# A change to a kernel

A Trainium2 kernel in raw Bass. Each change is traced through the code before it is run; then its result is given, and at the end why.

## The inputs

From the reference program:

~~~python
kernel_name = 'mk_macaron_d2_jaxref_r8_6e0142'
~~~

The reference program's inputs, by name, type and shape:

~~~text
L0_attn_x: float32 [8, 256, 128]
L0_attn_ln_gamma: float32 [128]
L0_attn_ln_beta: float32 [128]
L0_attn_w_qkv: float32 [128, 3072]
L0_attn_w_out: float32 [1024, 128]
L0_attn_b_out: float32 [128]
L0_ffn_ew: float32 [6, 3]
L0_ffn_act_w: float32 [6]
L0_ffn_We: float32 [20, 128, 128]
L0_ffn_be: float32 [20, 128]
L0_ffn_Wq: float32 [6, 128, 128]
L0_ffn_Wk: float32 [6, 128, 128]
L0_ffn_Wv: float32 [6, 128, 128]
L0_ffn_Wo: float32 [6, 128, 128]
L0_ffn_ln_g: float32 [128]
L0_ffn_ln_b: float32 [128]
L1_attn_in_proj_w: float32 [512, 128]
L1_attn_conv1d_w: float32 [256, 1, 4]
L1_attn_conv1d_bias: float32 [256]
L1_attn_x_proj_w: float32 [96, 256]
L1_attn_dt_proj_w: float32 [256, 64]
L1_attn_dt_proj_b: float32 [256]
L1_attn_A_log: float32 [256, 16]
L1_attn_D: float32 [256]
L1_attn_conv1db_w: float32 [256, 1, 4]
L1_attn_conv1db_bias: float32 [256]
L1_attn_x_projb_w: float32 [96, 256]
L1_attn_dt_projb_w: float32 [256, 64]
L1_attn_dt_projb_b: float32 [256]
L1_attn_A_b_log: float32 [256, 16]
L1_attn_D_b: float32 [256]
L1_attn_out_proj_w: float32 [128, 256]
L1_attn_fft_conv_w: float32 [512, 512, 5]
L1_attn_fft_conv_b: float32 [512]
L1_ffn_gate_w: float32 [128, 8]
L1_ffn_w1: float32 [8, 128, 64]
L1_ffn_w2: float32 [8, 64, 128]
L1_ffn_w3: float32 [8, 128, 64]
~~~

## The kernel

This version passes the check below. Parts that the changes do not touch are left out, as marked.

~~~python
from contextlib import ExitStack
import numpy as np
import concourse.bass as bass
from concourse import mybir
F32 = mybir.dt.float32
ALU = mybir.AluOpType
ACT = mybir.ActivationFunctionType
AX = mybir.AxisListType
P = 128
D = 128
B, N = 8, 256
TOK = B * N
TT = TOK // P
NODES = 6
HEADS, DH = 8, 16
SLOT = 32
GROUP = P // SLOT
NG = HEADS // GROUP
SUMROW = DH
LN_EPS = 1e-5
FFN_EPS = 1e-6
def node_sources(c):
    nsrc = min(c + 1, 5)
    first = c - nsrc
    edge = sum(min(i + 1, 5) for i in range(c))
    return (c, first + 1, first + nsrc // 2 + 1), (edge + nsrc - 1, edge, edge + nsrc // 2)
class Kernel:
    def __init__(self, nc, d, ctx):
        self.nc, self.d, self.ctx, self.sems = nc, d, ctx, {}
        self.x = self.sb("x", [P, TT, D])
        self.xT = self.sb("xT", [P, TOK])
        self.ident = self.sb("ident", [P, P])
        self.eps = self.sb("eps", [P, 1])
        self.eps6 = self.sb("eps6", [P, 1])
    def sb(self, name, shape, ctx=None, dt=F32):
        return (ctx or self.ctx).enter_context(self.nc.sbuf_tensor(f"sb_{name}", shape, dt))
    def psum(self, name, shape, ctx, dt=F32):
# ... lines 38 to 41 left out
    def sem(self, name, ctx):
        if id(ctx) not in self.sems:
            self.sems[id(ctx)] = []
            ctx.callback(self.clear, id(ctx))
        self.sems[id(ctx)].append(self.nc.alloc_semaphore(name=name))
        return self.sems[id(ctx)][-1]
def load_phase(k, gb):
    nc = k.nc
    with ExitStack() as ctx:
        loaded = k.sem("loaded", ctx)
        block = ctx.enter_context(nc.Block())
        @block.sync
        def _(sp):
            sp.dma_start(k.x[:, :, :], k.d["x"]).then_inc(loaded, 16)
            sp.dma_start(k.ident[:, :], k.d["ident"]).then_inc(loaded, 16)
            sp.dma_start(gb[:, :], k.d["at_gb"]).then_inc(loaded, 16)
            sp.wait_ge(loaded, 48)
        @block.vector
        def _(dve):
            nc.vector.memset(k.eps[:, :], LN_EPS)
            nc.vector.memset(k.eps6[:, :], FFN_EPS)
def norm_phase(k, tag, times=1, affine=None):
    nc = k.nc
    with ExitStack() as ctx:
# ... lines 66 to 78 left out
        block = ctx.enter_context(nc.Block())
        @block.vector
        def _(dve):
            for r in range(times):
                src = k.x if r == 0 else y
                if r:
                    dve.wait_ge(y_done, TT * r)
                with dve.Fori(0, TT) as t:
                    nc.vector.bn_stats(stats[:, bass.ds(t, 1), :], src[:, bass.ds(t, 1), :]).then_inc(stats_done, 1)
# ... lines 88 to 93 left out
                nc.vector.reciprocal(rs[:, :], sd[:, :]).then_inc(rs_done, 1)
                dve.wait_ge(mv_done, TT * (r + 1))
                dve.wait_ge(rs_done, r + 1)
                for t in range(TT):
                    nc.vector.tensor_scalar(y[:, t, :], src[:, t, :], mv[:, t, 0:1], rs[:, t:t + 1],
                                            ALU.subtract, ALU.mult).then_inc(y_done, 1)
        @block.tensor
        def _(pe):
            for g in range(TT // 4):
                pe.wait_ge(y_done, TT * (times - 1) + 4 * (g + 1))
                for i in range(4):
                    last = nc.tensor.transpose(tp[:, g, i * P:(i + 1) * P], y[:, 4 * g + i, :], k.ident[:, :])
                last.then_inc(tp_done, 1)
        @block.scalar
        def _(act):
            for r in range(times):
                act.wait_ge(mv_done, TT * (r + 1))
                nc.scalar.activation(sd[:, :], mv[:, :, 1], ACT.Sqrt, bias=k.eps[:, :]).then_inc(sd_done, 1)
            for g in range(TT // 4):
                act.wait_ge(tp_done, g + 1)
                dst = k.xT[:, g * 512:(g + 1) * 512]
                if affine:
                    nc.scalar.activation(dst, tp[:, g, :], ACT.Identity, scale=affine[0], bias=affine[1]).then_inc(xT_done, 1)
                else:
                    nc.scalar.activation(dst, tp[:, g, :], ACT.Copy).then_inc(xT_done, 1)
BF16 = mybir.dt.bfloat16
RUNS = (3, 2, 1)
ROWS = sum(RUNS) * DH
MAXROWS = 3 * HEADS
class FfnWeights:
    def __init__(self, k, ctx):
        self.wq = k.sb("ffn_wq", [P, NODES, D], ctx)
        self.wk = k.sb("ffn_wk", [P, NODES, D], ctx)
        self.wv = k.sb("ffn_wv", [P, NODES, D], ctx)
        self.we = k.sb("ffn_we", [P, NODES, D], ctx)
        self.wo = k.sb("ffn_wo", [P, NODES, D], ctx)
        self.bq = k.sb("ffn_bq", [P, NODES], ctx)
        self.bk = k.sb("ffn_bk", [P, NODES], ctx)
        self.bo = k.sb("ffn_bo", [P, NODES], ctx)
        self.identb = k.sb("ffn_identb", [P, P], ctx, BF16)
        self.hot = k.sb("ffn_hot", [P, HEADS], ctx)
def ffn_prepare(k, w):
    nc, d = k.nc, k.d
    with ExitStack() as ctx:
        weT = k.sb("prep_weT", [P, 3, NODES, D], ctx)
        wq = k.sb("prep_wq", [P, NODES, D], ctx)
        wk = k.sb("prep_wk", [P, NODES, D], ctx)
        wv = k.sb("prep_wv", [P, NODES, D], ctx)
        wo = k.sb("prep_wo", [P, NODES, D], ctx)
        we = k.sb("prep_we", [P, NODES, D], ctx)
# ... lines 144 to 148 left out
        bvo = k.sb("prep_bvo", [P, NODES], ctx)
        beq = k.sb("prep_beq", [P, NODES], ctx)
# ... lines 151 to 159 left out
        block = ctx.enter_context(nc.Block())
        loads = [(weT, "weT"), (wq, "wq"), (wk, "wk"), (wv, "wv"), (wo, "wo"), (we, "weq"),
                 (be, "be"), (ew, "ew"), (aw, "aw"), (w.hot, "hot")]
        @block.sync
        def _(sp):
            for t, n in loads:
                sp.dma_start(t[tuple([slice(None)] * len(t.shape))], d[n]).then_inc(loaded, 16)
        @block.tensor
        def _(pe):
            pe.wait_ge(loaded, 16 * len(loads))
            for c in range(NODES):
                for i, t in enumerate((wq, wk, wv)):
                    last = nc.tensor.matmul(ps[:, c, i * D:(i + 1) * D], weT[:, i, c, :], t[:, c, :], start=True, stop=True)
                last.then_inc(products, 1)
            for c in range(NODES):
                for i, t in enumerate((wq, wk, wv)):
                    last = nc.tensor.matmul(ps[:, 6, 4 * c + i:4 * c + i + 1], t[:, c, :], be[:, i, c:c + 1], start=True, stop=True)
            last.then_inc(biases, 1)
            pe.wait_ge(bv_sb, 1)
            for c in range(NODES):
                last = nc.tensor.matmul(ps[:, 7, c:c + 1], wo[:, c, :], bv[:, c:c + 1], start=True, stop=True)
            last.then_inc(bvo_ps, 1)
        @block.vector
        def _(dve):
            dve.wait_ge(loaded, 16 * len(loads))
            nc.vector.tensor_scalar(ewq[:, :], ew[:, 0, :], float(DH) ** -0.5, None, ALU.mult).then_inc(scaled, 1)
            nc.vector.tensor_copy(w.identb[:, :], k.ident[:, :])
            dve.wait_ge(scaled, 1)
            for c in range(NODES):
                dve.wait_ge(products, c + 1)
                nc.vector.tensor_scalar(w.wq[:, c, :], ps[:, c, 0:D], ewq[:, c:c + 1], None, ALU.mult)
                nc.vector.tensor_scalar(w.wk[:, c, :], ps[:, c, D:2 * D], ew[:, 1, c:c + 1], None, ALU.mult)
                nc.vector.tensor_scalar(w.wv[:, c, :], ps[:, c, 2 * D:3 * D], ew[:, 2, c:c + 1], None, ALU.mult)
                nc.vector.tensor_scalar(w.we[:, c, :], we[:, c, :], ew[:, 0, c:c + 1], None, ALU.mult)
                nc.vector.tensor_scalar(w.wo[:, c, :], wo[:, c, :], aw[:, c:c + 1], None, ALU.mult)
            dve.wait_ge(biases, 1)
            pb = ps[:, 6, 0:4 * NODES].rearrange("p (c e) -> p c e", e=4)
            nc.vector.tensor_tensor(bv[:, :], pb[:, :, 2], ew[:, 2, :], ALU.mult).then_inc(bv_sb, 1)
            nc.vector.tensor_tensor(w.bq[:, :], pb[:, :, 0], ewq[:, :], ALU.mult)
            nc.vector.tensor_tensor(w.bk[:, :], pb[:, :, 1], ew[:, 1, :], ALU.mult)
            nc.vector.tensor_tensor(beq[:, :], be[:, 0, :], ew[:, 0, :], ALU.mult).then_inc(chain, 1)
            dve.wait_ge(bvo_ps, 1)
# ... lines 202 to 512 stand in the diff
    nc = k.nc
    with ExitStack() as ctx:
        y = k.sb(f"{tag}_y", [P, TT, D], ctx)
        gb = k.sb(f"{tag}_gb", [P, 2, D], ctx)
        stats = k.sb(f"{tag}_stats", [P, TT, 6], ctx)
        mv = k.sb(f"{tag}_mv", [P, TT, 2], ctx)
        sd = k.sb(f"{tag}_sd", [P, TT], ctx)
        rs = k.sb(f"{tag}_rs", [P, TT], ctx)
        loaded = k.sem(f"{tag}_gb_loaded", ctx)
        tok_ps = k.sem(f"{tag}_tok_ps", ctx)
        tok_sb = k.sem(f"{tag}_tok_sb", ctx)
        step_done = k.sem(f"{tag}_end_steps", ctx)
        sd_done = k.sem(f"{tag}_end_sd", ctx)
        block = ctx.enter_context(nc.Block())
        @block.sync
        def _(sp):
            sp.dma_start(gb[:, :, :], k.d["ln_gb"].partition_broadcast(P)).then_inc(loaded, 16)
        @block.tensor
        def _(pe):
            for t in range(TT):
                g, i = divmod(t, 4)
                flat = banks[g // 2][:, :, :].rearrange("p a n -> p (a n)")
                last = nc.tensor.transpose(flat[:, (g % 2) * 512 + i * P:(g % 2) * 512 + (i + 1) * P],
                                           node[:, t * P:(t + 1) * P], k.ident[:, :])
                if i == 3:
                    last.then_inc(tok_ps, 1)
        @block.scalar
        def _(act):
            for g in range(TT // 4):
                act.wait_ge(tok_ps, g + 1)
                flat = banks[g // 2][:, :, :].rearrange("p a n -> p (a n)")
                nc.scalar.activation(y[:, 4 * g:4 * g + 4, :].rearrange("p t d -> p (t d)"),
                                     flat[:, (g % 2) * 512:(g % 2 + 1) * 512], ACT.Copy).then_inc(tok_sb, 1)
            act.wait_ge(step_done, 2 * TT)
            nc.scalar.activation(sd[:, :], mv[:, :, 1], ACT.Sqrt, bias=k.eps6[:, :]).then_inc(sd_done, 1)
        @block.vector
        def _(dve):
# ... lines 550 to 560 left out
            chained(nc.vector.tensor_scalar(gb[:, :, :], gb[:, :, :], 0.5, None, ALU.mult), 2 * TT + 1)
            chained(nc.vector.tensor_tensor(y[:, :, :], y[:, :, :], mv[:, :, 0:1].broadcast_to([P, TT, D]), ALU.subtract),
                    2 * TT + 2)
            dve.wait_ge(sd_done, 1)
            chained(nc.vector.reciprocal(rs[:, :], sd[:, :]), 2 * TT + 3)
# ... lines 566 to 573 left out
HA, DA = 16, 64
PAIRS = HA // 2
VBUFS = 4
class Unit:
    def __init__(self, b, p):
        self.b, self.p, self.n = b, p, b * PAIRS + p
# ... lines 580 to 582 left out
        for back in range(4):
# ... lines 584 to 593 left out
    for late in range(1, 4):
        step(*([None] * late + [Unit(B - 1, PAIRS - 1 - i) for i in range(4 - late)]))
def attn_phase(k):
    nc, d = k.nc, k.d
    with ExitStack() as ctx:
        wqk = k.sb("at_wqk", [P, 4, HA * DA], ctx)
        wv = k.sb("at_wv", [P, HA * DA], ctx)
        wo = k.sb("at_wo", [P, PAIRS, D], ctx)
        rope = k.sb("at_rope", [P, 2, N], ctx)
        bo = k.sb("at_bo", [P, D], ctx)
# ... lines 604 to 608 left out
        mx = k.sb("at_mx", [P, 2, 4], ctx)
        nmx = k.sb("at_nmx", [P, 2, 4], ctx)
        rsum = k.sb("at_rsum", [P, 2, 4], ctx)
        rinv = k.sb("at_rinv", [P, 2, 4], ctx)
        pr = k.sb("at_pr", [P, 2, 4, N], ctx)
        pt = k.sb("at_pt", [P, 2, 2, N], ctx)
# ... lines 615 to 624 left out
        block = ctx.enter_context(nc.Block())
        loads = [(wqk, "wqk"), (wv, "wv1"), (wo, "wout"), (rope, "rope")]
        @block.sync
        def _(sp):
            for t, n in loads:
                sp.dma_start(t[tuple([slice(None)] * len(t.shape))], d[n]).then_inc(s["loaded"], 16)
            sp.dma_start(bo[:, :], d["b_out"].partition_broadcast(P)).then_inc(s["loaded"], 16)
        @block.tensor
        def _(pe):
            def step(f, m, t, u):
# ... lines 635 to 642 left out
                if f:
# ... lines 644 to 646 left out
                    elif f.n:
                        pe.wait_ge(s["v_sb"], f.n)
# ... lines 649 to 651 left out
                    last.then_inc(s["v_ps"], 1)
# ... lines 653 to 662 left out
                if t:
                    pe.wait_ge(s["pn_sb"], t.n + 1)
                    if not isinstance(t.n, int) or t.n:
                        pe.wait_ge(s["pt_sb"], 2 * t.n)
# ... lines 667 to 680 left out
                if t:
                    pe.wait_ge(s["pt_sb"], 2 * t.n + 2)
                    if f:
                        pe.wait_ge(s["v_sb"], f.n + 1)
# ... lines 685 to 693 left out
        def _(dve):
            def step(f, m, t, u):
                if t:
                    dve.wait_ge(s["pr_sb"], t.n + 1)
                    nc.vector.reciprocal(rinv[:, t.p % 2, :], rsum[:, t.p % 2, :]).then_inc(s["rinv_sb"], 1)
# ... lines 699 to 712 left out
                if m:
                    dve.wait_ge(s["sc_ps"], m.n + 1)
                    nc.vector.tensor_reduce(mx[:, m.p % 2, :], sc[:, :, :], AX.X, ALU.max).then_inc(s["mx_sb"], 1)
                    dve.wait_ge(s["mx_sb"], m.n + 1)
                    nc.vector.tensor_scalar(nmx[:, m.p % 2, :], mx[:, m.p % 2, :], -(float(DA) ** -0.5), None, ALU.mult)\
                        .then_inc(s["nmx_sb"], 1)
# ... lines 719 to 733 left out
            nc.vector.tensor_tensor(k.x[:, :, :], k.x[:, :, :],
                                    bo[:, :].rearrange("p (o d) -> p o d", o=1).broadcast_to([P, TT, D]), ALU.add)\
                .then_inc(s["bias"], 1)
            dve.wait_ge(s["bias"], 1)
            attn_schedule(dve, step)
        @block.gpsimd
        def _(pool):
            def step(f, m, t, u):
                if f:
                    if f.p == 0:
                        if not isinstance(f.b, int) or f.b:
                            pool.wait_ge(s["v_ps"], f.n)
# ... lines 746 to 750 left out
                    nc.gpsimd.tensor_tensor(q[:, f.p % 2, :], rot[:, 0, 0, :], rot[:, 1, 0, :], ALU.add).then_inc(s["q_sb"], 1)
# ... lines 752 to 754 left out
        def _(act):
            def step(f, m, t, u):
# ... lines 757 to 764 left out
                if m:
                    act.wait_ge(s["nmx_sb"], m.n + 1)
                    for i in range(4):
                        last = nc.scalar.activation(pr[:, m.p % 2, i, :], sc[:, i, :], ACT.Exp, scale=float(DA) ** -0.5,
                                                    bias=nmx[:, m.p % 2, i:i + 1], accum_out=rsum[:, m.p % 2, i:i + 1])
# ... lines 770 to 775 left out
def moe_phase(k, tag):
# ... lines 777 to 779 left out
    with ExitStack() as ctx:
# ... lines 781 to 785 left out
        mx = k.sb(f"{tag}_mx", [P, TT], ctx)
# ... lines 787 to 802 left out
        block = ctx.enter_context(nc.Block())
# ... lines 804 to 810 left out
        def later(t, n=0):
            return not isinstance(t, int) or t > n
        @block.sync
        def _(sp):
            for t, n in loads:
                sp.dma_start(t[tuple([slice(None)] * len(t.shape))], d[n]).then_inc(s["loaded"], 16)
        @block.tensor
        def _(pe):
# ... lines 819 to 841 left out
            def two(pair):
# ... lines 843 to 858 left out
        def _(pool):
# ... lines 860 to 869 left out
            def two(pair):
# ... lines 871 to 882 left out
        def _(act):
            act.wait_ge(s["chain"], 2)
            nc.scalar.activation(lg[:, :, :], lg[:, :, :], ACT.Exp).then_inc(s["exp_sb"], 1)
            def step(t, p):
                act.wait_ge(s["u_sb"], t + 1)
                nc.scalar.activation(u1[:, p, :], u1[:, p, :], ACT.Silu).then_inc(s["g_sb"], 1)
                act.wait_ge(s["tp_ps"], t + 1)
                nc.scalar.activation(hT[:, p, :, :], tp[p][:, :, :], ACT.Copy).then_inc(s["hT_sb"], 1)
            schedule(act, step)
        @block.vector
        def _(dve):
# ... lines 894 to 931 left out
            def two(pair):
# ... lines 933 to 943 left out
CH_I, STATE, DT_RANK, TAPS = 256, 16, 64, 4
# ... lines 945 to 950 left out
class Seq:
    def __init__(self, b, parity):
        self.b, self.parity = b, parity
# ... lines 954 to 963 left out
def mamba_phase(k):
    nc, d = k.nc, k.d
    with ExitStack() as ctx:
# ... lines 967 to 1023 left out
        block = ctx.enter_context(nc.Block())
# ... lines 1025 to 1035 left out
        def _(sp):
            for t, n in loads:
                sp.dma_start(t[tuple([slice(None)] * len(t.shape))], d[n]).then_inc(s["loaded"], 16)
        @block.tensor
        def _(pe):
# ... lines 1041 to 1169 left out
            def step(f, m, o):
                for slot in range(8):
                    if m:
                        spread(m, slot)
                        frequency(m, slot)
                    if o and slot == 0:
                        total(o, UNITS - 1)
                    if m and slot:
                        total(m, slot - 1)
                    if f:
                        project(f, slot)
                    if o and slot == OUT_SLOT:
                        project_out(o, f, m)
# ... lines 1183 to 1187 left out
        def _(act):
            def front(f, slot):
                if slot == 0:
                    act.wait_ge(s["x_ps"], f.b + 1)
                    since(act, "cv_sb", 2 * f.b)
                    for r in range(2):
                        src = w_bank[:, :, :] if r == 0 else w_bank[:, :, ::-1]
# ... lines 1195 to 1295 left out
        def _(dve):
            def front(f, slot):
                if slot == 1:
                    for r in range(2):
                        dve.wait_ge(s["xp_sb"], 2 * f.b + r + 1)
                        since(dve, "xc_sb", 2 * (f.b - 1) + r + 1)
                        for tap in range(TAPS):
                            for c in range(DC):
                                src = xp[:, r, c, tap:tap + N]
# ... lines 1305 to 1439 left out
        def _(pool):
# ... lines 1441 to 1457 left out
def store_phase(k):
    nc = k.nc
    with ExitStack() as ctx:
        stored = k.sem("stored", ctx)
        block = ctx.enter_context(nc.Block())
        @block.sync
        def _(sp):
            sp.dma_start(k.d["out"], k.x[:, :, :]).then_inc(stored, 16)
            sp.wait_ge(stored, 16)
# ... lines 1467 to 1492 left out
def layout(i):
# ... lines 1494 to 1497 left out
    we = a["L0_ffn_We"][edges]
# ... lines 1499 to 1503 left out
    half = DA // 2
# ... lines 1505 to 1517 left out
    for r, n in enumerate(("x_proj_w", "x_projb_w")):
        wt = m[n].T.reshape(DC, P, DT_RANK + 2 * STATE).transpose(1, 0, 2)
# ... lines 1520 to 1577 left out
~~~

## The check

Each version is built for the chip and then run in the instruction-level simulator with its race detector on. The run must end, and the outputs must be finite and agree with the reference within bounds. A version can fail by a data race, a semaphore race, a deadlock, NaN or inf, wrong values, a read of memory that it has not written, or a refusal by the build. The simulator fills memory that was never written with NaN and refuses most reads of bytes that still belong to an earlier tile.

## Change 1, to the kernel above

~~~diff
--- before.py
+++ after.py
@@ -202,311 +202,350 @@
             nc.vector.tensor_tensor(bvo[:, :], ps[:, 7, 0:NODES], aw[:, :], ALU.mult).then_inc(chain, 1)
             dve.wait_ge(chain, 2)
             nc.vector.tensor_tensor(w.bo[:, :], bvo[:, :], beq[:, :], ALU.add)
+ITEMS = NODES * B
+SCORE_LAG, MAX_LAG, EXP_LAG, SUM_LAG, OUT_LAG = 2, 3, 4, 5, 6
+STACKS = 5
 class Item:
-    def __init__(self, c, b, parity):
-        self.c, self.b, self.parity = c, b, parity
-        self.n = b + B * c
-    def later(self, n):
-        return not isinstance(self.n, int) or self.n >= n
-STAGES = 4
-def ffn_schedule(engine, step):
-    def items(c, b, parity):
-        out = []
-        for back in range(STAGES):
-            cc, bb = (c, b - back) if not isinstance(b, int) or b >= back else (c - 1, b - back + B)
-            out.append(Item(cc, bb, (parity + back) % 2) if 0 <= cc < NODES else None)
-        return out
-    for c in range(NODES):
-        for b in range(4):
-            step(*items(c, b, b % 2))
-        with engine.Fori(2, B // 2) as pair:
-            for p in range(2):
-                step(*[Item(c, pair * 2 + (p - back), (p + back) % 2) for back in range(STAGES)])
-    for late in range(1, STAGES):
-        step(*[None] * late, *[Item(NODES - 1, B - 1 - i, (1 + i) % 2) for i in range(STAGES - late)])
+    def __init__(self, n):
+        self.n = n
+        self.c, self.b = divmod(n, B)
+        self.two = n % 2
+def ffn_item(step, lag):
+    return Item(step - lag) if 0 <= step - lag < ITEMS else None
 def ffn_phase(k, w, tag):
     nc, d = k.nc, k.d
     with ExitStack() as ctx:
         nodes = [k.xT] + [k.sb(f"{tag}_node{c}", [P, TOK], ctx) for c in range(NODES)]
+        qf = k.sb(f"{tag}_qf", [P, 2, 2, N], ctx)
         parts = k.sb(f"{tag}_parts", [P, 2, 6, N], ctx, BF16)
         r1 = k.sb(f"{tag}_r1", [P, 2, N], ctx)
-        stack = k.sb(f"{tag}_stack", [P, 2, 2, HEADS, N], ctx, BF16)
+        stack = k.sb(f"{tag}_stack", [P, STACKS, 2, HEADS, N], ctx, BF16)
         scr = [nc.dram_tensor(f"{tag}_scr{i}", (6, P, N), BF16).ap() for i in range(2)]
-        vsrc = k.sb(f"{tag}_vsrc", [P, 2, N], ctx)
         v = k.sb(f"{tag}_v", [P, 2, 2, HEADS, SLOT], ctx)
-        mx = k.sb(f"{tag}_mx", [P, 2, HEADS], ctx)
+        mx = k.sb(f"{tag}_mx", [P, 2, 2, HEADS], ctx)
+        nmx = k.sb(f"{tag}_nmx", [P, 2, HEADS], ctx)
         mr = k.sb(f"{tag}_mr", [P, 2, HEADS], ctx)
         mp = k.sb(f"{tag}_mp", [P, 2, 3, HEADS], ctx, BF16)
+        mrow = k.sb(f"{tag}_mrow", [MAXROWS, 2, N], ctx, BF16)
         pt = k.sb(f"{tag}_pt", [P, 2, NG, 2, GROUP, N], ctx)
         cs = k.sb(f"{tag}_cs", [P, NG, N], ctx)
         rsum = k.sb(f"{tag}_rsum", [P, NG, 2, GROUP], ctx)
         cn = k.sb(f"{tag}_cn", [P, 2, NG, GROUP, DH], ctx)
         cf = k.sb(f"{tag}_cf", [P, N], ctx)
-        mrow = k.sb(f"{tag}_mrow", [P, N], ctx, BF16)
         s_bank = [k.psum(f"{tag}_s{i}", [P, GROUP // 2, N], ctx) for i in range(2)]
         t_bank = [k.psum(f"{tag}_t{i}", [P, GROUP, N], ctx) for i in range(2)]
         act_bank = k.psum(f"{tag}_a", [P, 512], ctx)
         mix_bank = k.psum(f"{tag}_d", [P, 512], ctx)
-        names = ["rows_set", "hot_set", "v_zero", "qk_ps", "p1_sb", "r1_sb", "p2_sb", "p3_sb", "scr_in", "stack0", "stack1",
-                 "vsrc_sb", "v_ps", "v_sb", "s_ps", "mx_sb", "m1_sb", "mr_sb", "m2_sb", "mp_sb", "m_ps", "mc_sb", "m_sb",
+        mrow_ps = act_bank[0:MAXROWS, N:N + N // 2].bitcast(BF16)
+        names = ["rows_set", "hot_set", "v_zero", "qk_ps", "qf_sb", "hi_sb", "r1_sb", "mid_sb", "lo_sb", "scr_in", "stack0", "stack1",
+                 "v_ps", "v_sb", "s_ps", "mx_sb", "nmx_sb", "m1_sb", "mr_sb", "m2_sb", "mp_sb", "m_ps", "mrow_sb", "m_in",
                  "st_ps", "pt_sb", "ctx_ps", "cs_sb", "ct_ps", "rsum_sb", "cn_sb", "cb_ps", "cf_sb", "out_ps", "node_sb"]
         s = {n: k.sem(f"{tag}_{n}", ctx) for n in names}
         graph = ExitStack()
         block = graph.enter_context(nc.Block())
-        def slice_of(t, item):
-            return t[:, item.b * N:(item.b + 1) * N] if isinstance(item.b, int) else t[:, bass.ds(item.b * N, N)]
-        def wait_inputs(eng, item):
-            if item.c:
-                eng.wait_ge(s["node_sb"], item.n - B + 1)
+        steps = range(ITEMS + OUT_LAG)
+        def tokens(t, item):
+            return t[:, item.b * N:(item.b + 1) * N]
         @block.sync
         def _(sp):
-            def step(f, a, m, t):
-                if not f:
-                    return
-                out = scr[f.parity]
-                here = 16 * (f.n + 1)
-                sp.wait_ge(s["p3_sb"], here)
-                sp.dma_start(out.rearrange("t p n -> p t n"), parts[:, f.parity, :, :]).then_inc(s["scr_in"], 16)
-                for g in range(NG):
-                    if f.later(2):
-                        sp.wait_ge(s["st_ps"], 4 * f.n - 6 + 2 * g)
-                    if g == 0:
-                        sp.wait_ge(s["scr_in"], here)
-                    row = 0
-                    for n in RUNS:
-                        src = bass.AP(out.tensor, g * GROUP * N,
-                                      [[HEADS * N, n * DH], [(6 - n) * P * N, 2], [N, GROUP], [1, N]])
-                        sp.dma_start(stack[row:row + n * DH, f.parity, :, g * GROUP:(g + 1) * GROUP, :], src)\
-                            .then_inc(s[f"stack{g}"], 16)
-                        row += n * DH
-            ffn_schedule(sp, step)
+            for step in steps:
+                f = ffn_item(step, 1)
+                if f:
+                    out = scr[f.two]
+                    sp.wait_ge(s["lo_sb"], f.n + 1)
+                    if f.n >= 2:
+                        sp.wait_ge(s["stack0"], 16 * len(RUNS) * (f.n - 1))
+                        sp.wait_ge(s["stack1"], 16 * len(RUNS) * (f.n - 1))
+                    sp.dma_start(out.rearrange("t p n -> p t n"), parts[:, f.two, :, :]).then_inc(s["scr_in"], 16)
+                    sp.wait_ge(s["scr_in"], 16 * (f.n + 1))
+                    for g in range(NG):
+                        if f.n >= STACKS:
+                            sp.wait_ge(s["st_ps"], 4 * (f.n - STACKS) + 2 * g + 2)
+                        row = 0
+                        for n in RUNS:
+                            src = bass.AP(out.tensor, g * GROUP * N,
+                                          [[HEADS * N, n * DH], [(6 - n) * P * N, 2], [N, GROUP], [1, N]])
+                            sp.dma_start(stack[row:row + n * DH, f.n % STACKS, :, g * GROUP:(g + 1) * GROUP, :], src)\
+                                .then_inc(s[f"stack{g}"], 16)
+                            row += n * DH
+                m = ffn_item(step, MAX_LAG)
+                if m:
+                    sp.wait_ge(s["mrow_sb"], m.n + 1)
+                    if m.n >= STACKS:
+                        sp.wait_ge(s["st_ps"], 4 * (m.n - STACKS) + 4)
+                    sp.dma_start(stack[ROWS:ROWS + MAXROWS, m.n % STACKS, 0, :, :],
+                                 mrow[:, m.two, :].rearrange("p (o n) -> p o n", o=1).broadcast_to([MAXROWS, HEADS, N]))\
+                        .then_inc(s["m_in"], 16)
         @block.tensor
         def _(pe):
             def scores(a, j):
                 g, half, pair = j // 4, j // 2 % 2, j % 2
                 if j % 4 == 0:
                     pe.wait_ge(s[f"stack{g}"], 16 * len(RUNS) * (a.n + 1))
-                if a.later(1) or j >= 2:
-                    pe.wait_ge(s["mx_sb"], a.n * 8 + (j - 1))
-                if a.later(1) and j == 0:
-                    pe.wait_ge(s["mc_sb"], a.n)
+                if a.n * 8 + j >= 2:
+                    pe.wait_ge(s["mx_sb"], a.n * 8 + j - 1)
                 for h in range(2):
                     last = nc.tensor.matmul(s_bank[j % 2][:, h, :],
-                                            stack[0:ROWS, a.parity, 0, g * GROUP + pair * 2 + h, half * P:(half + 1) * P],
-                                            stack[0:ROWS, a.parity, 1, g * GROUP + pair * 2 + h, :], start=True, stop=True)
+                                            stack[0:ROWS, a.n % STACKS, 0, g * GROUP + pair * 2 + h, half * P:(half + 1) * P],
+                                            stack[0:ROWS, a.n % STACKS, 1, g * GROUP + pair * 2 + h, :], start=True, stop=True)
                 last.then_inc(s["s_ps"], 1)
-            def scores_t(m, i):
+            def scores_t(e, i):
                 g, half = divmod(i, 2)
-                if m.later(1) or i >= 2:
-                    pe.wait_ge(s["pt_sb"], m.n * 4 + (i - 1))
+                if i == 0:
+                    pe.wait_ge(s["m_in"], 16 * (e.n + 1))
+                if e.n * 4 + i >= 2:
+                    pe.wait_ge(s["pt_sb"], e.n * 4 + i - 1)
                 for h in range(GROUP):
-                    last = nc.tensor.matmul(t_bank[i % 2][:, h, :], stack[:, m.parity, 1, g * GROUP + h, half * P:(half + 1) * P],
-                                            stack[:, m.parity, 0, g * GROUP + h, :], start=True, stop=True)
+                    last = nc.tensor.matmul(t_bank[i % 2][:, h, :],
+                                            stack[:, e.n % STACKS, 1, g * GROUP + h, half * P:(half + 1) * P],
+                                            stack[:, e.n % STACKS, 0, g * GROUP + h, :], start=True, stop=True)
                 last.then_inc(s["st_ps"], 1)
-            def context(t, g):
-                pe.wait_ge(s["pt_sb"], t.n * 4 + 2 * g + 2)
-                for half in range(2):
-                    for h in range(GROUP):
-                        last = nc.tensor.matmul(act_bank[h * SLOT:(h + 1) * SLOT, g * N:(g + 1) * N],
-                                                v[:, t.parity, half, g * GROUP + h, :],
-                                                pt[:, t.parity, g, half, h, :], start=half == 0, stop=half == 1,
-                                                tile_position=(0, h * SLOT))
+            def queries(f):
+                if f.c:
+                    pe.wait_ge(s["node_sb"], f.n - B + 1)
+                if f.n > OUT_LAG - 1:
+                    pe.wait_ge(s["cn_sb"], f.n - OUT_LAG + 1)
+                elif f.n:
+                    pe.wait_ge(s["qf_sb"], f.n)
+                src = node_sources(f.c)[0]
+                for i, wt in enumerate((w.wq, w.wk)):
+                    last = nc.tensor.matmul(mix_bank[:, i * N:(i + 1) * N], wt[:, f.c, :], tokens(nodes[src[i]], f),
+                                            start=True, stop=True)
+                last.then_inc(s["qk_ps"], 1)
+            def values(m, e, o):
+                if o:
+                    pe.wait_ge(s["cf_sb"], o.n + 1)
+                elif e:
+                    pe.wait_ge(s["v_sb"], e.n)
+                    if m:
+                        pe.wait_ge(s["mrow_sb"], m.n)
+                if e:
+                    x = nodes[node_sources(e.c)[0][2]]
+                    for half in range(2):
+                        last = nc.tensor.matmul(act_bank[:, half * P:(half + 1) * P],
+                                                x[:, e.b * N + half * P:e.b * N + (half + 1) * P], w.wv[:, e.c, :],
+                                                start=True, stop=True)
+                    last.then_inc(s["v_ps"], 1)
+                if m:
+                    pe.wait_ge(s["mp_sb"], m.n + 1)
+                    for half in range(2):
+                        last = nc.tensor.transpose(mrow_ps[:, half * P:(half + 1) * P],
+                                                   mp[:, half, :, :].rearrange("p t h -> p (t h)"), w.identb[:, :])
+                    last.then_inc(s["m_ps"], 1)
+            def context(u):
+                e, m = (Item(x) if x < ITEMS else None for x in (u.n + 1, u.n + 2))
+                pe.wait_ge(s["pt_sb"], u.n * 4 + 4)
+                if e:
+                    pe.wait_ge(s["v_sb"], e.n + 1)
+                    if m:
+                        pe.wait_ge(s["mrow_sb"], m.n + 1)
+                elif u.n:
+                    pe.wait_ge(s["cf_sb"], u.n)
+                for g in range(NG):
+                    for half in range(2):
+                        for h in range(GROUP):
+                            last = nc.tensor.matmul(act_bank[h * SLOT:(h + 1) * SLOT, g * N:(g + 1) * N],
+                                                    v[:, u.two, half, g * GROUP + h, :],
+                                                    pt[:, u.two, g, half, h, :], start=half == 0, stop=half == 1,
+                                                    tile_position=(0, h * SLOT))
                 last.then_inc(s["ctx_ps"], 1)
-            def context_tok(t):
-                pe.wait_ge(s["cs_sb"], t.n + 1)
+            def context_tok(o):
+                pe.wait_ge(s["cs_sb"], o.n + 1)
+                if o.n:
+                    pe.wait_ge(s["node_sb"], o.n)
+                else:
+                    pe.wait_ge(s["qf_sb"], OUT_LAG)
                 for g in range(NG):
                     for half in range(2):
                         last = nc.tensor.transpose(mix_bank[:, (2 * g + half) * P:(2 * g + half + 1) * P],
                                                    cs[:, g, half * P:(half + 1) * P], k.ident[:, :])
                 last.then_inc(s["ct_ps"], 1)
-            def context_back(t):
-                pe.wait_ge(s["cn_sb"], t.n + 1)
+            def context_back(o):
+                pe.wait_ge(s["cn_sb"], o.n + 1)
                 for half in range(2):
                     last = nc.tensor.transpose(act_bank[:, half * P:(half + 1) * P],
                                                cn[:, half, :, :, :].rearrange("p g h e -> p (g h e)"), k.ident[:, :])
                 last.then_inc(s["cb_ps"], 1)
-            def output(t):
-                pe.wait_ge(s["cf_sb"], t.n + 1)
-                nc.tensor.matmul(mix_bank[:, 0:N], w.we[:, t.c, :], slice_of(nodes[node_sources(t.c)[0][0]], t),
+            def output(o):
+                f = Item(o.n + OUT_LAG) if o.n + OUT_LAG < ITEMS else None
+                if f:
+                    pe.wait_ge(s["qf_sb"], f.n + 1)
+                pe.wait_ge(s["cf_sb"], o.n + 1)
+                nc.tensor.matmul(mix_bank[:, 0:N], w.we[:, o.c, :], tokens(nodes[node_sources(o.c)[0][0]], o),
                                  start=True, stop=False)
-                nc.tensor.matmul(mix_bank[:, 0:N], w.wo[:, t.c, :], cf[:, :], start=False, stop=True).then_inc(s["out_ps"], 1)
-            def step(f, a, m, t):
-                if m:
-                    pe.wait_ge(s["vsrc_sb"], m.n + 1)
-                    if m.later(2):
-                        pe.wait_ge(s["cf_sb"], m.n - 1)
-                    elif m.n:
-                        pe.wait_ge(s["v_sb"], m.n)
-                    for half in range(2):
-                        last = nc.tensor.matmul(act_bank[:, half * P:(half + 1) * P], vsrc[:, m.parity, half * P:(half + 1) * P],
-                                                w.wv[:, m.c, :], start=True, stop=True)
-                    last.then_inc(s["v_ps"], 1)
+                nc.tensor.matmul(mix_bank[:, 0:N], w.wo[:, o.c, :], cf[:, :], start=False, stop=True).then_inc(s["out_ps"], 1)
+            pe.wait_ge(s["rows_set"], 1)
+            pe.wait_ge(s["hot_set"], STACKS)
+            pe.wait_ge(s["v_zero"], 2)
+            for step in steps:
+                f, a, m = ffn_item(step, 0), ffn_item(step, SCORE_LAG), ffn_item(step, MAX_LAG)
+                e, u, o = ffn_item(step, EXP_LAG), ffn_item(step, SUM_LAG), ffn_item(step, OUT_LAG)
+                if u:
+                    scores_t(u, 3)
+                if a:
+                    scores(a, 0)
+                    scores(a, 1)
+                if o:
+                    context_tok(o)
+                if a:
+                    scores(a, 2)
+                if e:
+                    scores_t(e, 0)
+                if a:
+                    scores(a, 3)
                 if f:
-                    src = node_sources(f.c)[0]
-                    wait_inputs(pe, f)
-                    if f.later(4):
-                        pe.wait_ge(s["node_sb"], f.n - 3)
-                    elif f.n:
-                        pe.wait_ge(s["r1_sb"], f.n)
-                    for i, wt in enumerate((w.wq, w.wk)):
-                        last = nc.tensor.matmul(mix_bank[:, i * N:(i + 1) * N], wt[:, f.c, :], slice_of(nodes[src[i]], f),
-                                                start=True, stop=True)
-                    last.then_inc(s["qk_ps"], 1)
-                if t:
-                    if m:
-                        pe.wait_ge(s["v_sb"], m.n + 1)
-                    elif t.later(1):
-                        pe.wait_ge(s["cf_sb"], t.n)
-                    context(t, 0)
-                if m:
-                    pe.wait_ge(s["mp_sb"], m.n + 1)
-                    for half in range(2):
-                        last = nc.tensor.transpose(
-                            s_bank[0][ROWS:ROWS + MAXROWS, 0, half * P // 2:(half + 1) * P // 2].bitcast(BF16),
-                            mp[:, half, :, :].rearrange("p t h -> p (t h)"), w.identb[:, :])
-                    last.then_inc(s["m_ps"], 1)
-                if t:
-                    context(t, 1)
-                if m:
-                    pe.wait_ge(s["m_sb"], m.n + 1)
-                for i in range(4):
-                    if t and i == 0:
-                        if f:
-                            pe.wait_ge(s["r1_sb"], f.n + 1)
-                        else:
-                            pe.wait_ge(s["node_sb"], t.n)
-                        context_tok(t)
-                    if m:
-                        scores_t(m, i)
-                    if a and i:
-                        scores(a, 2 * i - 2)
-                        scores(a, 2 * i - 1)
-                    if t and i == 2:
-                        context_back(t)
-                if t:
-                    output(t)
+                    queries(f)
+                if o:
+                    context_back(o)
+                if a:
+                    scores(a, 4)
+                if e:
+                    scores_t(e, 1)
+                if a:
+                    scores(a, 5)
+                values(m, e, o)
                 if a:
                     scores(a, 6)
+                if e:
+                    scores_t(e, 2)
+                if a:
                     scores(a, 7)
-            pe.wait_ge(s["rows_set"], 1)
-            pe.wait_ge(s["hot_set"], 2)
-            pe.wait_ge(s["v_zero"], 2)
-            ffn_schedule(pe, step)
+                if o:
+                    output(o)
+                if u:
+                    context(u)
+        @block.scalar
+        def _(act):
+            def exponent(e, i):
+                g, half = divmod(i, 2)
+                act.wait_ge(s["st_ps"], e.n * 4 + i + 1)
+                if e.n >= 2 and i == 0:
+                    act.wait_ge(s["ctx_ps"], e.n - 1)
+                nc.scalar.activation(pt[:, e.two, g, half, :, :], t_bank[i % 2][:, :, :], ACT.Exp).then_inc(s["pt_sb"], 1)
+            act.wait_ge(s["rows_set"], 1)
+            act.wait_ge(s["v_zero"], 2)
+            for step in steps:
+                f, m, e = ffn_item(step, 0), ffn_item(step, MAX_LAG), ffn_item(step, EXP_LAG)
+                u, o = ffn_item(step, SUM_LAG), ffn_item(step, OUT_LAG)
+                if o:
+                    act.wait_ge(s["ctx_ps"], o.n + 1)
+                    if o.n:
+                        act.wait_ge(s["ct_ps"], o.n)
+                    nc.scalar.activation(cs[:, :, :].rearrange("p g n -> p (g n)"), act_bank[:, :], ACT.Copy)\
+                        .then_inc(s["cs_sb"], 1)
+                if u:
+                    exponent(u, 3)
+                if e:
+                    exponent(e, 0)
+                if o:
+                    act.wait_ge(s["cb_ps"], o.n + 1)
+                    if o.n:
+                        act.wait_ge(s["out_ps"], o.n)
+                    nc.scalar.activation(cf[:, :], act_bank[:, 0:N], ACT.Copy).then_inc(s["cf_sb"], 1)
+                if f:
+                    act.wait_ge(s["qk_ps"], f.n + 1)
+                    if f.n >= 2:
+                        act.wait_ge(s["r1_sb"], f.n - 1)
+                    for i, bias in enumerate((w.bq, w.bk)):
+                        last = nc.scalar.activation(qf[:, f.two, i, :], mix_bank[:, i * N:(i + 1) * N], ACT.Identity,
+                                                    bias=bias[:, f.c:f.c + 1])
+                    last.then_inc(s["qf_sb"], 1)
+                if e:
+                    exponent(e, 1)
+                    act.wait_ge(s["v_ps"], e.n + 1)
+                    if e.n >= 2:
+                        act.wait_ge(s["ctx_ps"], e.n - 1)
+                    nc.scalar.activation(v[:, e.two, :, :, 0:DH],
+                                         act_bank[:, 0:N].rearrange("p (a h e) -> p a h e", a=2, h=HEADS),
+                                         ACT.Copy).then_inc(s["v_sb"], 1)
+                if m:
+                    act.wait_ge(s["m_ps"], m.n + 1)
+                    if m.n >= 2:
+                        act.wait_ge(s["m_in"], 16 * (m.n - 1))
+                    nc.scalar.activation(mrow[:, m.two, :], mrow_ps, ACT.Copy).then_inc(s["mrow_sb"], 1)
+                if e:
+                    exponent(e, 2)
         @block.vector
         def _(dve):
-            def first_rest(f):
-                dve.wait_ge(s["p1_sb"], f.n + 1)
-                if f.later(1):
-                    dve.wait_ge(s["p3_sb"], 16 * f.n)
-                for i, bias in enumerate((w.bq, w.bk)):
-                    last = nc.vector.scalar_tensor_tensor(r1[:, i, :], mix_bank[:, i * N:(i + 1) * N], bias[:, f.c:f.c + 1],
-                                                          parts[:, f.parity, 5 * i, :], ALU.add, ALU.subtract)
-                last.then_inc(s["r1_sb"], 1)
-            def step(f, a, m, t):
-                if m:
-                    dve.wait_ge(s["mx_sb"], m.n * 8 + 8)
-                    nc.vector.tensor_scalar(mp[:, :, 0, :], mx[:, :, :], -1.0, None, ALU.mult).then_inc(s["m1_sb"], 1)
-                    dve.wait_ge(s["m1_sb"], m.n + 1)
-                    nc.vector.scalar_tensor_tensor(mr[:, :, :], mx[:, :, :], -1.0, mp[:, :, 0, :], ALU.mult, ALU.subtract)\
-                        .then_inc(s["mr_sb"], 1)
-                    dve.wait_ge(s["mr_sb"], m.n + 1)
-                    nc.vector.tensor_copy(mp[:, :, 1, :], mr[:, :, :]).then_inc(s["m2_sb"], 1)
-                    dve.wait_ge(s["m2_sb"], m.n + 1)
-                    nc.vector.tensor_tensor(mp[:, :, 2, :], mr[:, :, :], mp[:, :, 1, :], ALU.subtract).then_inc(s["mp_sb"], 1)
-                if f:
-                    first_rest(f)
-                if m:
-                    dve.wait_ge(s["mc_sb"], m.n + 1)
-                    nc.vector.tensor_copy(stack[ROWS:ROWS + MAXROWS, m.parity, 0, :, :],
-                                          mrow[ROWS:ROWS + MAXROWS, :].rearrange("p (o n) -> p o n", o=1)
-                                          .broadcast_to([MAXROWS, HEADS, N])).then_inc(s["m_sb"], 1)
-                if f:
-                    dve.wait_ge(s["r1_sb"], f.n + 1)
-                    nc.vector.tensor_copy(parts[:, f.parity, 1:5:3, :], r1[:, :, :]).then_inc(s["p2_sb"], 1)
-                if t:
-                    dve.wait_ge(s["ct_ps"], t.n + 1)
-                    ct = mix_bank[:, :].rearrange("p (g a h e) -> p g a h e", g=NG, a=2, h=GROUP)
-                    nc.vector.reciprocal(rsum[:, :, :, :], ct[:, :, :, :, SUMROW]).then_inc(s["rsum_sb"], 1)
-                    dve.wait_ge(s["rsum_sb"], t.n + 1)
-                    for half in range(2):
-                        last = nc.vector.tensor_tensor(
-                            cn[:, half, :, :, :], ct[:, :, half, :, 0:DH],
-                            rsum[:, :, half, :].rearrange("p g (h o) -> p g h o", o=1).broadcast_to([P, NG, GROUP, DH]),
-                            ALU.mult)
-                    last.then_inc(s["cn_sb"], 1)
-                for j in range(8):
-                    if a:
-                        g, half, pair = j // 4, j // 2 % 2, j % 2
-                        dve.wait_ge(s["s_ps"], a.n * 8 + j + 1)
-                        head = g * GROUP + pair * 2
-                        nc.vector.tensor_reduce(mx[:, half, head:head + 2], s_bank[j % 2][:, :, :], AX.X, ALU.max)\
-                            .then_inc(s["mx_sb"], 1)
-                    if t and j == 5:
-                        dve.wait_ge(s["out_ps"], t.n + 1)
-                        nc.vector.tensor_scalar(slice_of(nodes[t.c + 1], t), mix_bank[:, 0:N], w.bo[:, t.c:t.c + 1], None,
-                                                ALU.add).then_inc(s["node_sb"], 1)
+            def row_max(a, j):
+                g, half, pair = j // 4, j // 2 % 2, j % 2
+                dve.wait_ge(s["s_ps"], a.n * 8 + j + 1)
+                if a.n >= 2 and j == 0:
+                    dve.wait_ge(s["nmx_sb"], a.n - 1)
+                head = g * GROUP + pair * 2
+                nc.vector.tensor_reduce(mx[:, a.two, half, head:head + 2], s_bank[j % 2][:, :, :], AX.X, ALU.max)\
+                    .then_inc(s["mx_sb"], 1)
+            def normalize(o):
+                dve.wait_ge(s["ct_ps"], o.n + 1)
+                ct = mix_bank[:, :].rearrange("p (g a h e) -> p g a h e", g=NG, a=2, h=GROUP)
+                nc.vector.reciprocal(rsum[:, :, :, :], ct[:, :, :, :, SUMROW]).then_inc(s["rsum_sb"], 1)
+                dve.wait_ge(s["rsum_sb"], o.n + 1)
+                if o.n:
+                    dve.wait_ge(s["cb_ps"], o.n)
+                for half in range(2):
+                    last = nc.vector.tensor_tensor(
+                        cn[:, half, :, :, :], ct[:, :, half, :, 0:DH],
+                        rsum[:, :, half, :].rearrange("p g (h o) -> p g h o", o=1).broadcast_to([P, NG, GROUP, DH]),
+                        ALU.mult)
+                last.then_inc(s["cn_sb"], 1)
             nc.vector.memset(stack[ROWS:P, :, :, :, :], 0.0).then_inc(s["rows_set"], 1)
             dve.wait_ge(s["rows_set"], 1)
-            for p in range(2):
+            for p in range(STACKS):
                 nc.vector.tensor_copy(stack[ROWS:P, p, 1, :, :],
                                       w.hot[ROWS:P, :].rearrange("p (h o) -> p h o", o=1).broadcast_to([P - ROWS, HEADS, N]))\
                     .then_inc(s["hot_set"], 1)
-            ffn_schedule(dve, step)
+            for step in steps:
+                a, o = ffn_item(step, SCORE_LAG), ffn_item(step, OUT_LAG)
+                for j in range(8):
+                    if a:
+                        row_max(a, j)
+                    if o and j == 1:
+                        normalize(o)
+                if o:
+                    dve.wait_ge(s["out_ps"], o.n + 1)
+                    nc.vector.tensor_scalar(tokens(nodes[o.c + 1], o), mix_bank[:, 0:N], w.bo[:, o.c:o.c + 1], None,
+                                            ALU.add).then_inc(s["node_sb"], 1)
         @block.gpsimd
         def _(pool):
-            def step(f, a, m, t):
-                if m:
-                    if m.later(2):
-                        pool.wait_ge(s["v_ps"], m.n - 1)
-                    wait_inputs(pool, m)
-                    nc.gpsimd.tensor_copy(vsrc[:, m.parity, :], slice_of(nodes[node_sources(m.c)[0][2]], m))\
-                        .then_inc(s["vsrc_sb"], 1)
-                if f:
-                    pool.wait_ge(s["p2_sb"], f.n + 1)
-                    nc.gpsimd.tensor_tensor(parts[:, f.parity, 2:4, :], r1[:, :, :], parts[:, f.parity, 1:5:3, :], ALU.subtract)\
-                        .then_inc(s["p3_sb"], 16)
+            def negate(m):
+                pool.wait_ge(s["mx_sb"], m.n * 8 + 8)
+                if m.n:
+                    pool.wait_ge(s["mp_sb"], m.n)
+                nc.gpsimd.tensor_scalar(nmx[:, :, :], mx[:, m.two, :, :], -1.0, None, ALU.mult).then_inc(s["nmx_sb"], 1)
+                pool.wait_ge(s["nmx_sb"], m.n + 1)
+                if m.n:
+                    pool.wait_ge(s["m_ps"], m.n)
+                nc.gpsimd.tensor_copy(mp[:, :, 0, :], nmx[:, :, :]).then_inc(s["m1_sb"], 1)
+                pool.wait_ge(s["m1_sb"], m.n + 1)
+                nc.gpsimd.tensor_tensor(mr[:, :, :], nmx[:, :, :], mp[:, :, 0, :], ALU.subtract).then_inc(s["mr_sb"], 1)
+                pool.wait_ge(s["mr_sb"], m.n + 1)
+                nc.gpsimd.tensor_copy(mp[:, :, 1, :], mr[:, :, :]).then_inc(s["m2_sb"], 1)
+                pool.wait_ge(s["m2_sb"], m.n + 1)
+                nc.gpsimd.tensor_tensor(mp[:, :, 2, :], mr[:, :, :], mp[:, :, 1, :], ALU.subtract).then_inc(s["mp_sb"], 1)
+            def split(f):
+                pool.wait_ge(s["qf_sb"], f.n + 1)
+                if f.n >= 2:
+                    pool.wait_ge(s["scr_in"], 16 * (f.n - 1))
+                nc.gpsimd.tensor_copy(parts[:, f.two, 0:6:5, :], qf[:, f.two, :, :]).then_inc(s["hi_sb"], 1)
+                pool.wait_ge(s["hi_sb"], f.n + 1)
+                if f.n:
+                    pool.wait_ge(s["lo_sb"], f.n)
+                nc.gpsimd.tensor_tensor(r1[:, :, :], qf[:, f.two, :, :], parts[:, f.two, 0:6:5, :], ALU.subtract)\
+                    .then_inc(s["r1_sb"], 1)
+                pool.wait_ge(s["r1_sb"], f.n + 1)
+                nc.gpsimd.tensor_copy(parts[:, f.two, 1:5:3, :], r1[:, :, :]).then_inc(s["mid_sb"], 1)
+                pool.wait_ge(s["mid_sb"], f.n + 1)
+                nc.gpsimd.tensor_tensor(parts[:, f.two, 2:4, :], r1[:, :, :], parts[:, f.two, 1:5:3, :], ALU.subtract)\
+                    .then_inc(s["lo_sb"], 1)
             nc.gpsimd.memset(v[:, :, :, :, SUMROW:SLOT], 0.0).then_inc(s["v_zero"], 1)
             pool.wait_ge(s["v_zero"], 1)
             nc.gpsimd.memset(v[:, :, :, :, SUMROW:SUMROW + 1], 1.0).then_inc(s["v_zero"], 1)
-            ffn_schedule(pool, step)
-        @block.scalar
-        def _(act):
-            def step(f, a, m, t):
+            for step in steps:
+                f, m = ffn_item(step, 0), ffn_item(step, MAX_LAG)
                 if m:
-                    act.wait_ge(s["v_ps"], m.n + 1)
-                    nc.scalar.activation(v[:, m.parity, :, :, 0:DH],
-                                         act_bank[:, 0:N].rearrange("p (a h e) -> p a h e", a=2, h=HEADS),
-                                         ACT.Copy).then_inc(s["v_sb"], 1)
+                    negate(m)
                 if f:
-                    act.wait_ge(s["qk_ps"], f.n + 1)
-                    if f.later(2):
-                        act.wait_ge(s["scr_in"], 16 * (f.n - 1))
-                    for i, bias in enumerate((w.bq, w.bk)):
-                        last = nc.scalar.activation(parts[:, f.parity, 5 * i, :], mix_bank[:, i * N:(i + 1) * N], ACT.Identity,
-                                                    bias=bias[:, f.c:f.c + 1])
-                    last.then_inc(s["p1_sb"], 1)
-                if m:
-                    act.wait_ge(s["m_ps"], m.n + 1)
-                    if m.later(1):
-                        act.wait_ge(s["m_sb"], m.n)
-                    nc.scalar.activation(mrow[ROWS:ROWS + MAXROWS, :],
-                                         s_bank[0][ROWS:ROWS + MAXROWS, 0, 0:N // 2].bitcast(BF16), ACT.Copy)\
-                        .then_inc(s["mc_sb"], 1)
-                if t:
-                    act.wait_ge(s["ctx_ps"], 2 * t.n + 2)
-                    nc.scalar.activation(cs[:, :, :].rearrange("p g n -> p (g n)"), act_bank[:, :], ACT.Copy)\
-                        .then_inc(s["cs_sb"], 1)
-                for i in range(4):
-                    if m:
-                        g, half = divmod(i, 2)
-                        act.wait_ge(s["st_ps"], m.n * 4 + i + 1)
-                        nc.scalar.activation(pt[:, m.parity, g, half, :, :], t_bank[i % 2][:, :, :], ACT.Exp)\
-                            .then_inc(s["pt_sb"], 1)
-                    if t and i == 1:
-                        act.wait_ge(s["cb_ps"], t.n + 1)
-                        nc.scalar.activation(cf[:, :], act_bank[:, 0:N], ACT.Copy).then_inc(s["cf_sb"], 1)
-            act.wait_ge(s["rows_set"], 1)
-            ffn_schedule(act, step)
+                    split(f)
         graph.close()
         ffn_end(k, tag, nodes[NODES], t_bank)
 def ffn_end(k, tag, node, banks):
~~~

### Trace

1. Hunks, in order.
 - `Item`, `ffn_item` and lags: a software pipeline, `steps = range(54)`, replaces `ffn_schedule`. At step s: f=s, a=s-2, m=s-3, e=s-4, u=s-5, o=s-6. On the sync queue f=s-1.
 - Buffers: new `qf`, `nmx`; `stack` goes from 2 to 5 slots; `mx` doubles; `mrow` becomes [24, 2, N]; `vsrc` goes. `mrow_ps` is now bytes of `act_bank` instead of `s_bank[0]`.
 - Semaphores: `qf_sb`, `hi_sb`, `mid_sb`, `lo_sb`, `nmx_sb`, `mrow_sb`, `m_in` are new.
 - Sync: the scratch DMA, stack DMAs and a new broadcast DMA of `mrow`.
 - PE: reordered, with new `queries` and `values`.
 - Scalar, vector, gpsimd: the split and negation move to gpsimd; `qf`, `v` and `mrow` are scalar copies.

2. Space. `nodes` adds 48 KiB, `stack` 40, `pt` 32, `parts` 6, `qf` 4, `v` 4, the rest about 8. With `x`, `xT` (16) and FFN weights (15) this is about 173 KiB, and `ffn_end` adds about 9. That is well below 208. PSUM is 2 + 4 + 1 + 1 = 8 banks, as before.

3. Operand legality. `act_bank[0:24, 256:384].bitcast(BF16)` is [24, 256] bf16. Each transpose turns [128, 24] bf16 into [24, 128] bf16 with the bf16 `w.identb`. Gpsimd touches only `mx`, `nmx`, `mp`, `mr`, `qf`, `parts`, `r1`, `v`, all SBUF. The `mrow` DMA is bf16 to bf16 and repeats only its source. These close.

4. Could the engines deadlock? PE order at step s: t(u,3), a0, a1, `context_tok(o)`, a2, t(e,0), a3, `queries(f)`, `context_back(o)`, a4, t(e,1), a5, `values`, a6, t(e,2), a7, `output(o)`, `context(u)`. Middle trip s=20 (o=14, u=15, e=16, m=17, a=18):
 - a0 needs `stack0` of item 18, issued in sync step 19 from `lo_sb` 19. Pool splits 18 in step 18.
 - `context_tok(14)` needs `cs_sb` 15, which needs `ctx_ps` 15, made by `context(14)` at step 19.
 - t(16,0) needs `m_in` of 16, issued in sync step 19 after `mrow_sb` 17 of act step 19.
 - `queries(20)` needs `cn_sb` 15; the vector queue reaches `normalize(14)` after j=1, and PE issued a0 and a1 earlier.
 - `values` needs `cf_sb` 15 and `mp_sb` 18; pool's `negate(17)` precedes `split(20)`.
 - `context(15)` needs `pt_sb` 64, from `exponent(15,3)` of this step, plus `v_sb` 17 and `mrow_sb` 18, all earlier in PE's supply.
 No cycle. At the tail u=47 waits `cf_sb` 47, item 46 at step 52, where o=46. At step 4 `v_sb` is waited at 0, which holds.

5. Semaphore counts. Can two `m_in` DMAs be in flight? DMA m+1 follows `mrow_sb` m+2, hence the transposes of m+1, which PE issues after t(m,0) waited `m_in` 16(m+1). Closed. For `stack0`, item f's DMAs may issue while f-1's run: sync waits only 48(f-1). The Trainium skill's DMA page says that DMAs sharing a semaphore can fill each other's count, and one queue does not order completion. Whether the check orders DMAs of one queue cannot be read here. The old code could also issue item f's stack DMAs ahead of PE's wait for f-1's stack (`st_ps` at 4f-6 precedes it), and that pattern did not fail the check there; a residual risk remains.

6. Reuse of SBUF. `qf` two steps later waits `r1_sb` f-1; `parts` waits `scr_in` 16(f-1); `r1` waits `lo_sb` f; `mx` waits `nmx_sb` a-1; `nmx` waits `mp_sb` m; `mp` waits `m_ps` m; `mrow` waits `m_in` 16(m-1); `cn` waits `cb_ps` o; `cf` waits `out_ps` o. Stack slot n%5 waits `st_ps` 4(n-5)+4. Each count covers the last reader.

7. `mix_bank`. `queries(f)` waits `cn_sb` f-5 (item o); `output(o)` waits `qf_sb` f+1; the next `context_tok` waits `node_sb` o+1. Tenants are serialised over the whole bank, scalar and vector readers included.

8. `act_bank`, the new double tenancy. Tenants in one step: `cs` read, `context_back` write, `cf` read, `values` matmuls on columns 0..255, transposes on columns 256..383, `v` and `mrow` reads, `context`. `cs` closes by `cs_sb` → `ct_ps` → `cn_sb`, `cf` by `cf_sb` o+1, `context` by `v_sb` e+1 and `mrow_sb` m+1. Between the two halves of `values`:
 - PE: `last.then_inc(s["v_ps"], 1)`, then only `pe.wait_ge(s["mp_sb"], m.n + 1)`, then the two transposes into `mrow_ps`.
 - Scalar: `act.wait_ge(s["v_ps"], e.n + 1)`, then the `v` copy reads `act_bank[:, 0:N]`.
 Is the `v` read ordered with the transposes? First such trip s=4: e=0, m=1. PE raises `v_ps` to 1. Scalar, past `exponent(0,1)`, may read all 128 partitions of columns 0..255. PE, once `mp_sb` is 2, writes partitions 0..23 of the same 2 KiB bank.

9. Does anything else order that pair? `mp_sb` comes from `negate(1)`: `mx_sb` 16, `mp_sb` 1, `m_ps` 1, and gpsimd's own chain. None of these follows `v_sb` 1. The scalar `v` copy waits on `v_ps` and, from e=2, on `ctx_ps` e-1; neither follows `m_ps` of this step. `v_sb` is next waited in `context`, after the transposes. So the pair is unordered at s=4 and in every step through s=50, where both m and e exist.

10. Different columns do not excuse it. The Trainium skill's PSUM page says a TensorE write and a ScalarE read of one bank × 32-partition quadrant collide even at disjoint columns, raising an error and corrupting reads. Quadrant 0 is shared. The replaced code put `mrow_ps` in `s_bank[0]`, and its `context(t, 0)` waited `v_sb` m+1, so the `v` read had the bank alone.

11. Remaining places. The PE accumulation in `context` is contiguous per quadrant, so the transposes' bit clearing breaks no open group. The one-hot and zero rows of all five slots are guarded by `hot_set` 5 and `rows_set` 1. Arithmetic is otherwise the same three-way bf16 split.

12. Weighing: no deadlock, space or value fault was found. The `v` copy against the transposes in `act_bank` is unordered on every schedule; it is the first fault expected, as a PSUM bank conflict. The remaining doubt is whether the detector judges by bank or by bytes, and next the `stack0` overlap. The forecast is a data race.

Verdict before the run: it fails with a data race (chance of passing: 30 in 100).

### Result

The version failed with a data race.

~~~text
PsumBankConflict: PSUM bank conflict (core 0): Activation READ(ps_f0_a) and the earlier PE WRITE(ps_f0_a) both use PSUM bank 6, partitions 0-31, and nothing orders them: the earlier instruction is PE instruction #126 and engine Activation is only synchronized with PE instructions through #124.
Prior Instruction I-1203 :  PE Matmult out=[dt.bfloat16@ps_f0_a_set+640:[[1024, 24], [1, 128]]] in=[dt.bfloat16@sb_ffn_identb_set:[[128, 128], [1, 128]], dt.bfloat16@sb_f0_mp_set+24:[[48, 128], [1, 24]]] start_tensor_calc=True stop_tensor_calc=True is_transpose=True tile_size=(128, 32) tile_position=(0, 0)  update:S[f0_m_ps]++1
Current Instruction I-5385 : ACT Activation wait:S[f0_v_ps]>=1 out=[dt.float32@sb_f0_v_set:[[1024, 128], [32, 16], [1, 16]]] in=[dt.float32@ps_f0_a_set:[[512, 128], [1, 256]], 0, 1, 0] func=ActivationFunctionType.Copy  update:S[f0_v_sb]++1
~~~

## Trying a fix

Steps 8 and 9 of the trace found this. The `v` copy waiting `f0_v_ps` >= 1 reaches only PE #124; transpose #126, at bf16 offset 640 = 512 + 128 in `ps_f0_a`, is the second half of `mrow_ps`. The transposes need a wait on `v_sb`.

~~~diff
--- before.py
+++ after.py
@@ -329,4 +329,6 @@
                 if m:
                     pe.wait_ge(s["mp_sb"], m.n + 1)
+                    if e:
+                        pe.wait_ge(s["v_sb"], e.n + 1)
                     for half in range(2):
                         last = nc.tensor.transpose(mrow_ps[:, half * P:(half + 1) * P],
~~~

The transposes now follow the `v` read. No cycle appears: scalar reaches that copy through `exponent(e, 1)`, whose matmuls PE issued before `values`, and `ctx_ps` e-1 comes from the previous step. Step 3 has no e and skips the wait. The `mrow` read is already held before `context`. Overlapping `stack0` and `stack1` DMAs remain the main doubt, though waits on them were likely passed before this message. A pass is more likely than not. Chance of passing: 77 in 100.

The patched version passed the check.

The run confirms that one wait on `v_sb` before the transposes satisfies the check; nothing was run on a chip. The patch cures the fault: the second PE write now follows the `v` read. It gives up the overlap of transposes and `v` copy; where m and e both exist, the `v_sb` wait in `context` is already met. Issuing the transposes ahead of the `v` matmuls would be another place.

## Why change 1 failed

A count raised between two PE writes to one bank orders only the earlier write before its waiter; the later one must be ordered with the reader in some other way, here by a wait on `v_sb`. The rule, in the message and in the Trainium skill's PSUM page, is bank × 32-partition quadrant, not bytes. Before the change the second tenant lay in `s_bank[0]`, so no transpose followed the `v` matmuls into `act_bank` before the `v_sb` wait. By that page the chip raises `PSUM_COLLISION` and mostly corrupts the read if the two overlap (not run).

The trace in hindsight. Steps 8 to 10 decided it: the pair, the first trip and the missing order all match the message.

A slip in step 6: "Stack slot n%5 waits `st_ps` 4(n-5)+4" holds for group 1 and the `mrow` broadcast. Group 0's stack DMAs wait on `4 * (f.n - STACKS) + 2 * g + 2`, which is 4(n-5)+2. That still covers group 0's readers.

A second slip, in step 9: "`v_sb` is next waited in `context`" does not hold at s=4, where u does not exist. There the next wait in the failing version is `pe.wait_ge(s["v_sb"], e.n)` in the `values` of step 5. That is also after the transposes of step 4, so the conclusion stands.

The result settles step 12's doubt, since the checker judges by bank and quadrant. The stack DMAs of step 5 are unchanged in the patched version, and the check passes them. Step 5 goes too far where it says that item f's DMAs may issue while f-1's run, because it leaves out `sp.wait_ge(s["scr_in"], 16 * (f.n + 1))`. The scratch DMA of item f is issued after f-1's stack DMAs on the same queue and runs over 128 partitions, so on all 16 engines. Each engine's semaphore write lands only after that engine's earlier writes, so once this wait is passed f-1's stack DMAs have landed. Their increments therefore come before those of item f, and PE's wait for f-1 is not filled early. This is reasoned from the DMA page that step 5 names and was not run on a chip. No deciding step rested on left-out lines.

To carry over. When a change moves a second result into a PSUM bank, check that every read of the first result is ordered with all PE writes to that bank and quadrant, even in disjoint columns.
